# A change to a kernel

A Trainium2 kernel in raw Bass for eight cores. Each change is traced through the code before it is run; then its result is given, and at the end why.

## The inputs

The reference program's inputs, by name, type and shape, before any split over the cores:

~~~text
L0_attn_hidden_states: float32 [4, 4096, 1024]
L0_attn_norm_w: float32 [1024]
L0_attn_in_proj_w: float32 [4384, 1024]
L0_attn_conv_w: float32 [2304, 4]
L0_attn_conv_b: float32 [2304]
L0_attn_dt_bias: float32 [32]
L0_attn_A_log: float32 [32]
L0_attn_D: float32 [32]
L0_attn_ssm_norm_w: float32 [2048]
L0_attn_out_proj_w: float32 [1024, 2048]
L0_attn_post_norm_w: float32 [1024]
L0_attn_gate_w: float32 [2752, 1024]
L0_attn_up_w: float32 [2752, 1024]
L0_attn_down_w: float32 [1024, 2752]
L0_ffn_w_gate: int32 [3072, 1024]
L0_ffn_w_up: int32 [3072, 1024]
L0_ffn_w_down: int32 [1024, 3072]
~~~

## The kernel

This version passes the check below. Parts that the changes do not touch are left out, as marked.

~~~python
import contextlib
import numpy as np
import ml_dtypes
import concourse.bass as bass
import concourse.mybir as mybir
from concourse.bass_utils import run_bass_kernel_spmd
F32 = mybir.dt.float32
BF16 = mybir.dt.bfloat16
I32 = mybir.dt.int32
AF = mybir.ActivationFunctionType
ALU = mybir.AluOpType
AX = mybir.AxisListType
T = 2048
NTIL = T // 128
Q = 128
NCH = T // Q
NH, HPD, DS = 32, 64, 128
DM, DIN, CONV_DIM, DIP = 1024, 2048, 2304, 4384
NDC = DM // 128
NCC = CONV_DIM // 128
INTER1, INTER2 = 2752, 3072
EPS_LN, EPS_RMS = 1e-5, 1e-6
CLAMP = 30.0
CW = 2052
SCL = 1.0 / 127.0
FCONST_VALS = [1e-5, 1e-6, 1.0, 30.0, 0.0, 0.5, -1.0, 2.0]
OFF = {}
def _mk_off():
    o = 0
    for name, nbytes in [
            ("c_ssmw", 4096), ("c_postw", 2048), ("c_dexp", 4096), ("c_dtb", 128),
            ("c_A", 128), ("c_triu_f", 512), ("c_triu_b", 256), ("c_ident", 256),
            ("c_identf", 512), ("c_smask", 32), ("c_fconst", 32), ("c_convw", 320),
# ... lines 34 to 39 left out
        OFF[name] = o
# ... lines 41 to 44 left out
def ts(i, n=128):
    return slice(i * n, (i + 1) * n)
def build():
    nc = bass.Bass("TRN2", target_bir_lowering=False)
    es = contextlib.ExitStack()
    def din(name, shape, dtype=F32):
        return nc.dram_tensor(name, shape, dtype, kind="ExternalInput").ap()
    def dint(name, shape, dtype=F32):
        return nc.dram_tensor(name, shape, dtype, kind="Internal").ap()
    x_own, x_pre = din("x_own", [T, DM]), din("x_pre", [T, DM])
    w_in, w_out = din("w_in", [DM, DIP]), din("w_out", [DIN, DM])
    w_g1, w_u1 = din("w_g1", [DM, INTER1]), din("w_u1", [DM, INTER1])
    w_d1 = din("w_d1", [INTER1, DM])
    w_g2, w_u2 = din("w_g2", [DM, INTER2], I32), din("w_u2", [DM, INTER2], I32)
    w_d2 = din("w_d2", [INTER2, DM], I32)
# ... lines 60 to 67 left out
    out = nc.dram_tensor("out", [T, DM], F32, kind="ExternalOutput").ap()
    xn_dram = dint("xn_dram", [T, DM])
    sz_dram = dint("sz_dram", [T, DIN], BF16)
    xf_dram = dint("xf_dram", [128, NDC * T], BF16)
    xfp_dram = dint("xfp_dram", [128, NDC * T], BF16)
    h1_dram = dint("h1_dram", [T, DM])
# ... lines 74 to 76 left out
    arena = es.enter_context(nc.sbuf_tensor("ARENA", [128, OFF["END"]], mybir.dt.uint8))
    abase = nc.lookup_mloc(arena).addr
    P0 = es.enter_context(nc.psum_tensor("P0", [128, 2048], F32))
    P1 = es.enter_context(nc.psum_tensor("P1", [128, 1024], F32))
    PT = es.enter_context(nc.psum_tensor("PT", [128, 512], BF16))
    PS = es.enter_context(nc.psum_tensor("PS", [128, 512], F32))
    def cv(name, off, shape, dtype):
        return nc.alloc_sbuf_tensor_at(name, shape, dtype, offset=abase + off)
    def sem(name):
        return es.enter_context(nc.semaphore(name))
    c_ssmw = cv("c_ssmw", OFF["c_ssmw"], [128, DIN], BF16)
    c_postw = cv("c_postw", OFF["c_postw"], [128, DM], BF16)
    c_dexp = cv("c_dexp", OFF["c_dexp"], [128, DIN], BF16)
    c_dtb = cv("c_dtb", OFF["c_dtb"], [32, 1], F32)
    c_A = cv("c_A", OFF["c_A"], [32, 1], F32)
    c_triu_f = cv("c_triu_f", OFF["c_triu_f"], [128, 128], F32)
    c_triu_b = cv("c_triu_b", OFF["c_triu_b"], [128, 128], BF16)
    c_ident = cv("c_ident", OFF["c_ident"], [128, 128], BF16)
    c_identf = cv("c_identf", OFF["c_identf"], [128, 128], F32)
    c_smask = cv("c_smask", OFF["c_smask"], [128, 1], F32)
    c_fconst = cv("c_fconst", OFF["c_fconst"], [128, 8], F32)
    c_convw = cv("c_convw", OFF["c_convw"], [128, NCC * 4], F32)
# ... lines 99 to 105 left out
    dt2 = cv("dt2", OFF["dt2"], [32, 2 * T], F32)
# ... lines 107 to 109 left out
    with nc.Block() as block:
        @block.sync
        def _(e):
            for dst, src in ((c_dtb, dtb_bc), (c_triu_f, triu_f_h), (c_triu_b, triu_b_h),
                             (c_ident, ident_b_h), (c_identf, ident_f_h),
                             (c_smask, smask_h), (c_fconst, fconst_h), (c_A, alog_bc),
                             (c_convw, conv_w), (c_convb, conv_b), (nwcol, nwcol_h)):
                e.dma_start(dst[:, :], src).then_inc(k_ld, 16)
            e.wait_ge(k_ld, 16 * 11)
        @block.gpsimd
        def _(e):
            e.dma_start(c_ssmw[:, :], ssm_w_bc).then_inc(k_ldg, 16)
            e.dma_start(c_postw[:, :], post_w_bc).then_inc(k_ldg, 16)
            e.dma_start(c_dexp[:, :], d_exp_bc).then_inc(k_ldg, 16)
            e.wait_ge(k_ldg, 48)
        @block.scalar
        def _(e):
            e.wait_ge(k_ld, 16 * 11)
            e.activation(c_A[:, :], c_A[:, :], AF.Exp).then_inc(k_exp, 1)
        @block.vector
        def _(e):
            e.wait_ge(k_exp, 1)
            e.tensor_scalar_mul(c_A[:, :], c_A[:, :], -1.0)
# ... lines 133 to 172 left out
        def _(e):
            for k in range(NT2):
                e.wait_ge(a_x[k % 2], 16 * (k // 2 + 1))
                e.activation(A_q[k % 2][:, :], A_x[k % 2][:, :], AF.Square,
                             accum_out=A_ssq[:, k:k + 1]).then_inc(a_sq, 1)
            e.wait_ge(a_stv, 4)
            e.activation(A_scr[:, :], A_var[:, :], AF.Ln, bias=EPS_LN).then_inc(a_sta, 1)
            e.wait_ge(a_sta, 1)
            e.activation(rstdln[:, :], A_scr[:, :], AF.Exp, scale=-0.5).then_inc(a_sta, 1)
            e.wait_ge(a_stv, 6)
            e.activation(A_scr[:, :], A_scr[:, :], AF.Ln, bias=EPS_RMS).then_inc(a_sta, 1)
            e.wait_ge(a_sta, 3)
            e.activation(r1col[:, :], A_scr[:, :], AF.Exp, scale=-0.5).then_inc(a_sta, 1)
# ... lines 186 to 222 left out
        def _(e):
            for k in range(NT2):
                for d in range(NDC):
                    u = 8 * k + d
                    pp = P1[:, 0:128] if d % 2 == 0 else P1[:, 512:640]
                    if d == 0:
                        e.wait_ge(a_nrm, k + 1)
                    if u >= 2:
                        e.wait_ge(a_ev, u - 1)
                    e.transpose(pp, A_n[k % 2][:, ts(d)], c_identf[:, :]).then_inc(a_tr, 1)
            e.wait_ge(a_sta, 4)
            e.transpose(PS[0:32, 128:256], r1col[:, :], c_identf[:, :]).then_inc(a_rowtr, 1)
# ... lines 235 to 269 left out
    NU = 38
# ... lines 271 to 273 left out
        b_mm, b_ev, b_cv, b_si = sem(s + "mm"), sem(s + "ev"), sem(s + "cv"), sem(s + "si")
# ... lines 275 to 282 left out
            def _(e):
                e.dma_start(r1bc[:, :], bass.AP(row_dram.tensor, T if pre else 0,
                                                [[0, 128], [1, T]])).then_inc(b_r1, 16)
                if pre:
                    for n in range(4):
                        th = n % 2
                        if n:
                            e.wait_ge(b_mm, (0, 9, 18, 28)[n])
                        e.dma_start(
                            bass.AP(xfh, 0, [[NDC * 1024, 128], [1024, NDC], [1, 1024]]),
                            bass.AP(xfp_dram.tensor, th * 1024,
                                    [[NDC * T, 128], [T, NDC], [1, 1024]])).then_inc(b_x, 16)
# ... lines 295 to 479 left out
    def phase_C(pre):
        s = "cp_" if pre else "cm_"
        c_tr, c_ev = sem(s + "tr"), sem(s + "ev")
# ... lines 483 to 486 left out
            c_hs = sem(s + "hs")
# ... lines 488 to 497 left out
        with nc.Block() as block:
# ... lines 499 to 544 left out
                def transpose(q, src, dt_):
                    pp = (tsl_f if dt_ == F32 else tsl_b)[q]
                    ident = c_identf if dt_ == F32 else c_ident
                    np_, nf = src.shape[0], src.shape[1]
                    e.transpose(pp[0:nf, 0:np_], src, ident[0:np_, 0:np_]).then_inc(c_tr, 1)
                    n_tr[0] += 1
                    n_tr[1 + q] = n_tr[0]
# ... lines 552 to 633 left out
                def evict(q, dst, dt_):
                    pp = (tsl_f if dt_ == F32 else tsl_b)[q]
                    nf, np_ = dst.shape[0], dst.shape[1]
                    n_ev[0] += 1
                    e.wait_ge(c_tr, n_ev[0])
                    e.tensor_copy(dst, pp[0:nf, 0:np_]).then_inc(c_ev, 1)
# ... lines 640 to 767 left out
            def _(e):
                def stage_a(ch):
# ... lines 770 to 772 left out
                    if ch >= 2:
                        e.wait_ge(c_c1, ch - 1)
                    e.activation(gam[p][:, :], lamend[p][:, :], AF.Exp).then_inc(c_ag, 1)
                    if not pre:
                        if ch >= 2:
                            e.wait_ge(c_ez, ch - 1)
                        e.activation(pt[p][:, 0:NH], lam_tok[p][:, :], AF.Exp).then_inc(c_ap, 1)
                if not pre:
                    e.wait_ge(c_h, 16)
                    e.activation(H_bf[:, :], Hst[:, :], AF.Copy).then_inc(c_hb, 1)
                stage_a(0)
                for ch in range(NCH):
# ... lines 785 to 788 left out
                    for h in range(NH):
                        e.wait_ge(c_vd, ch * NH + h + 1)
                        e.activation(Est[h % 3][:, :], Est[h % 3][:, :],
                                     AF.Exp).then_inc(c_ee, 1)
                    e.wait_ge(c_xn[(ch + 1) % 2], 16 * ((ch + 1) // 2)) if ch else None
                    if ch:
# ... lines 795 to 800 left out
                    e.activation(cscr[:, :], y_acc[:, :], AF.Square,
                                 accum_out=ssq[:, :]).then_inc(c_rms, 1)
                    e.wait_ge(c_rms, 3 * ch + 1)
                    e.activation(ssq[:, :], ssq[:, :], AF.Ln, bias=EPS_RMS,
                                 scale=1.0 / DIN).then_inc(c_rms, 1)
                    e.wait_ge(c_rms, 3 * ch + 2)
                    e.activation(ssq[:, :], ssq[:, :], AF.Exp, scale=-0.5).then_inc(c_rms, 1)
                    if ch + 1 < NCH:
                        e.wait_ge(c_z, ch + 1)
# ... lines 810 to 814 left out
    def phase_ffn(first):
        s = "e_" if first else "f_"
        inter = INTER1 if first else INTER2
        nk = 22 if first else 24
        f_w, f_h = sem(s + "w"), [sem(s + "h0"), sem(s + "h1")]
        f_tr, f_ev = sem(s + "tr"), sem(s + "ev")
        if first:
            f_rms, f_hn = sem(s + "rms"), sem(s + "hn")
        else:
            f_xt = [sem(s + "xt0"), sem(s + "xt1")]
        f_gu, f_si, f_mul, f_dn = sem(s + "gu"), sem(s + "si"), sem(s + "mul"), sem(s + "dn")
        f_add, f_st = sem(s + "add"), [sem(s + "st0"), sem(s + "st1")]
        if first:
            wg = cv("wg1", OFF["R_C"], [128, NDC * inter], BF16)
            wu = cv("wu1", OFF["R_D"], [128, NDC * inter], BF16)
            wd = cv("wd1", OFF["R_D"] + 44032, [128, 22 * DM], BF16)
            hn = [cv(f"E_hn{p}", OFF["R_B"] + 8192 + p * 2048, [128, DM], BF16)
                  for p in range(2)]
            xt = [cv(f"E_hnT{p}", OFF["R_B"] + 12288 + p * 2048, [128, NDC * 128], BF16)
                  for p in range(2)]
            h2t = cv("E_h2t", OFF["R_B"] + 21888, [128, 22 * 128], BF16)
            sqs = cv("E_sqs", OFF["dt2"], [128, DM], F32)
            ssqE = cv("E_ssq", OFF["devscr"], [128, 2], F32)
            parts = [(0, 1024), (1024, 1024), (2048, 704)]
        else:
            wg = cv("wg2", OFF["R_C"], [128, NDC * inter], BF16)
            wu = cv("wu2", OFF["R_D"], [128, NDC * inter], BF16)
            wd = cv("wd2", OFF["R_D"] + 49152, [128, 21 * DM], BF16)
            wdb = cv("wd2b", OFF["dt2"], [128, 3 * DM], BF16)
            xt = [cv(f"F_xf{p}", OFF["c_ssmw"] + p * 2048, [128, NDC * 128], BF16)
                  for p in range(2)]
            xo = [cv(f"F_x{p}", OFF["R_B"] + 8192 + p * 4096, [128, DM], F32) for p in range(2)]
            h2t = cv("F_h3t", OFF["R_B"] + 22528, [128, 24 * 128], BF16)
            parts = [(0, 1024), (1024, 1024), (2048, 1024)]
        h1t = [cv(f"{s}h1{p}", OFF["R_B"] + p * 4096, [128, DM], F32) for p in range(2)]
        h2 = cv(s + "hh", OFF["R_B"] + 16384, [128, inter], BF16)
        tsl = [P1[:, 640:704].bitcast(BF16), PT[:, 256:384]]
        sl = [P0[:, 0:1024], P0[:, 1024:2048]]
        nfr = NDC if first else 0
        ntr = nfr + nk
        def kw(k):
            return min(128, inter - k * 128)
        def wdk(k, q):
            if first or k < 21:
                return wd[0:kw(k), k * DM + q * 512:k * DM + (q + 1) * 512]
            return wdb[:, (k - 21) * DM + q * 512:(k - 21) * DM + (q + 1) * 512]
        def tr_front(i):
            return 0 if i == 0 else nfr + (i - 1) * ntr
        def tr_hid(i):
            return nfr * min(i + 2, NTIL) + i * nk
        with nc.Block() as block:
            @block.gpsimd
            def _(e):
                wgh, wuh, wdh = (w_g1, w_u1, w_d1) if first else (w_g2, w_u2, w_d2)
                for dst, src in ((wg, wgh), (wu, wuh)):
                    e.dma_start(bass.AP(dst, 0, [[NDC * inter, 128], [inter, NDC], [1, inter]]),
                                bass.AP(src.tensor, 0, [[inter, 128], [128 * inter, NDC],
                                                        [1, inter]])).then_inc(f_w, 16)
                nd = 22 if first else 21
                e.dma_start(bass.AP(wd, 0, [[nd * DM, 128], [DM, 21], [1, DM]]),
                            bass.AP(wdh.tensor, 0, [[DM, 128], [128 * DM, 21], [1, DM]])
                            ).then_inc(f_w, 16)
                if first:
                    e.dma_start(bass.AP(wd, 21 * DM, [[22 * DM, 64], [1, DM]]),
                                bass.AP(wdh.tensor, 21 * 128 * DM, [[DM, 64], [1, DM]])
                                ).then_inc(f_w, 16)
                    for i in range(NTIL):
                        e.wait_ge(f_add, 2 * (i + 1))
                        e.dma_start(h1_dram[ts(i), :], h1t[i % 2][:, :]).then_inc(f_st[i % 2], 16)
                    e.wait_ge(f_st[0], 16 * (NTIL // 2))
                    e.wait_ge(f_st[1], 16 * (NTIL // 2))
                else:
                    e.dma_start(bass.AP(wdb, 0, [[3 * DM, 128], [DM, 3], [1, DM]]),
                                bass.AP(wdh.tensor, 21 * 128 * DM,
                                        [[DM, 128], [128 * DM, 3], [1, DM]])).then_inc(f_w, 16)
            @block.sync
            def _(e):
                if first:
                    for i in range(NTIL):
                        if i >= 2:
                            e.wait_ge(f_st[i % 2], 16 * (i // 2))
                        e.dma_start(h1t[i % 2][:, :], h1_dram[ts(i), :]).then_inc(f_h[i % 2], 16)
                    return
                for i in range(NTIL + 1):
                    if i < NTIL:
                        if i >= 2:
                            e.wait_ge(f_gu, 6 * (i - 1))
                        e.dma_start(xt[i % 2][:, :],
                                    bass.AP(xf_dram.tensor, i * 128,
                                            [[NDC * T, 128], [T, NDC], [1, 128]])
                                    ).then_inc(f_xt[i % 2], 16)
                    j = i - 1
                    if j >= 0:
                        p = j % 2
                        if j >= 2:
                            e.wait_ge(f_add, 3 * (j - 1))
                            e.dma_start(out[ts(j - 2), :], h1t[p][:, :]).then_inc(f_st[p], 16)
                            e.wait_ge(f_st[p], 16 * (j // 2))
                        e.dma_start(h1t[p][:, :], h1_dram[ts(j), :]).then_inc(f_h[p], 16)
                        e.dma_start(xo[p][:, :], x_own[ts(j), :]).then_inc(f_h[p], 16)
                for j in (NTIL - 2, NTIL - 1):
                    e.wait_ge(f_add, 3 * (j + 1))
                    e.dma_start(out[ts(j), :], h1t[j % 2][:, :]).then_inc(f_st[j % 2], 16)
                e.wait_ge(f_st[0], 16 * (NTIL // 2))
                e.wait_ge(f_st[1], 16 * (NTIL // 2))
            @block.tensor
            def _(e):
                n_tr = [0, 0, 0]
                def transpose(q, src):
                    np_, nf = src.shape[0], src.shape[1]
                    if n_tr[1 + q]:
                        e.wait_ge(f_ev, n_tr[1 + q])
                    e.transpose(tsl[q][0:nf, 0:np_], src, c_ident[0:np_, 0:np_]).then_inc(f_tr, 1)
                    n_tr[0] += 1
                    n_tr[1 + q] = n_tr[0]
                def front(i):
                    e.wait_ge(f_hn, i + 1)
                    for dc in range(NDC):
                        transpose(dc % 2, hn[i % 2][:, ts(dc)])
                e.wait_ge(f_w, 64)
                if first:
                    front(0)
                for i in range(NTIL):
                    for pi, (cb, cn) in enumerate(parts):
                        u = 3 * i + pi
                        for j, w in ((0, wg), (1, wu)):
                            if pi == 0 and j == 0:
                                if first:
                                    e.wait_ge(f_ev, tr_front(i) + NDC)
                                else:
                                    e.wait_ge(f_xt[i % 2], 16 * (i // 2 + 1))
                            if u:
                                if j == 0:
                                    e.wait_ge(f_si, u)
                                else:
                                    e.wait_ge(f_mul, u)
                            for dc in range(NDC):
                                xs = xt[i % 2][:, ts(dc)]
                                o = dc * inter + cb
                                e.matmul(sl[j][:, 0:512], xs, w[:, o:o + 512],
                                         start=(dc == 0), stop=(dc == NDC - 1))
                                mm = e.matmul(sl[j][:, 512:cn], xs, w[:, o + 512:o + cn],
                                              start=(dc == 0), stop=(dc == NDC - 1))
                            mm.then_inc(f_gu, 1)
                    if first and i + 1 < NTIL:
                        front(i + 1)
                    e.wait_ge(f_mul, 3 * (i + 1))
                    for k in range(nk):
                        transpose(k % 2, h2[:, k * 128:k * 128 + kw(k)])
                    e.wait_ge(f_ev, n_tr[0])
                    if i:
                        e.wait_ge(f_add, (2 if first else 3) * i)
                    for k in range(nk):
                        for q, pb in ((0, P1), (1, PS)):
                            mm = e.matmul(pb[:, 0:512], h2t[0:kw(k), ts(k)], wdk(k, q),
                                          start=(k == 0), stop=(k == nk - 1))
                    mm.then_inc(f_dn, 1)
            @block.scalar
            def _(e):
                def front(i):
                    p = i % 2
                    e.wait_ge(f_h[p], 16 * (i // 2 + 1))
                    if i >= 1:
                        e.wait_ge(f_rms, 3 * i)
                    if i >= 2:
                        e.wait_ge(f_hn, i - 1)
                    e.activation(sqs[:, :], h1t[p][:, :], AF.Square,
                                 accum_out=ssqE[:, p:p + 1]).then_inc(f_rms, 1)
                    e.wait_ge(f_rms, 3 * i + 1)
                    e.activation(ssqE[:, p:p + 1], ssqE[:, p:p + 1], AF.Ln, bias=EPS_RMS,
                                 scale=1.0 / DM).then_inc(f_rms, 1)
                    e.wait_ge(f_rms, 3 * i + 2)
                    e.activation(ssqE[:, p:p + 1], ssqE[:, p:p + 1], AF.Exp,
                                 scale=-0.5).then_inc(f_rms, 1)
                if first:
                    front(0)
                for i in range(NTIL):
                    for pi, (cb, cn) in enumerate(parts):
                        u = 3 * i + pi
                        e.wait_ge(f_gu, 2 * (u + 1))
                        if pi == 0 and i:
                            e.wait_ge(f_tr, tr_hid(i - 1) + nk)
                        e.activation(h2[:, cb:cb + cn], sl[0][:, 0:cn], AF.Silu,
                                     scale=1.0 if first else SCL).then_inc(f_si, 1)
                    if first and i + 1 < NTIL:
                        front(i + 1)
            @block.vector
            def _(e):
                n_ev = [0]
                def evict(q, dst):
                    nf, np_ = dst.shape[0], dst.shape[1]
                    n_ev[0] += 1
                    e.wait_ge(f_tr, n_ev[0])
                    e.tensor_copy(dst, tsl[q][0:nf, 0:np_]).then_inc(f_ev, 1)
                def front(i):
                    p = i % 2
                    e.wait_ge(f_rms, 3 * (i + 1))
                    if i >= 2:
                        e.wait_ge(f_tr, tr_front(i - 2) + NDC)
                    e.scalar_tensor_tensor(hn[p][:, :], h1t[p][:, :], ssqE[:, p:p + 1],
                                           c_postw[:, :], ALU.mult, ALU.mult).then_inc(f_hn, 1)
                    if i >= 2:
                        e.wait_ge(f_gu, 6 * (i - 1))
                    for dc in range(NDC):
                        evict(dc % 2, xt[p][:, ts(dc)])
                if first:
                    front(0)
                for i in range(NTIL):
                    p = i % 2
                    for pi, (cb, cn) in enumerate(parts):
                        u = 3 * i + pi
                        e.wait_ge(f_si, u + 1)
                        e.tensor_tensor(h2[:, cb:cb + cn], h2[:, cb:cb + cn], sl[1][:, 0:cn],
                                        ALU.mult).then_inc(f_mul, 1)
                    if first and i + 1 < NTIL:
                        front(i + 1)
                    if i:
                        e.wait_ge(f_dn, i)
                    for k in range(nk):
                        evict(k % 2, h2t[0:kw(k), ts(k)])
                    e.wait_ge(f_dn, i + 1)
                    if first:
                        e.wait_ge(f_h[p], 16 * (i // 2 + 1))
                        e.tensor_tensor(h1t[p][:, 0:512], h1t[p][:, 0:512], P1[:, 0:512],
                                        ALU.add).then_inc(f_add, 1)
                        e.tensor_tensor(h1t[p][:, 512:1024], h1t[p][:, 512:1024], PS[:, 0:512],
                                        ALU.add).then_inc(f_add, 1)
                    else:
                        e.wait_ge(f_h[p], 32 * (i // 2 + 1))
                        e.scalar_tensor_tensor(h1t[p][:, 0:512], P1[:, 0:512], SCL * SCL,
                                               h1t[p][:, 0:512], ALU.mult,
                                               ALU.add).then_inc(f_add, 1)
                        e.scalar_tensor_tensor(h1t[p][:, 512:1024], PS[:, 0:512], SCL * SCL,
                                               h1t[p][:, 512:1024], ALU.mult,
                                               ALU.add).then_inc(f_add, 1)
                        e.wait_ge(f_add, 3 * i + 2)
                        e.tensor_tensor(h1t[p][:, :], h1t[p][:, :], xo[p][:, :],
                                        ALU.add).then_inc(f_add, 1)
    phase_ffn(True)
    phase_ffn(False)
# ... lines 1055 to 1105 left out
~~~

## The check

Each version is built for the chip and then run in the instruction-level simulator with its race detector on. The run must end, and the outputs must be finite and agree with the reference within bounds. A version can fail by a data race, a semaphore race, a deadlock, NaN or inf, wrong values, a read of memory that it has not written, or a refusal by the build. The simulator fills memory that was never written with NaN and refuses most reads of bytes that still belong to an earlier tile. The race detector takes semaphore waits and drains, with what follows from them, as order. Queue order serves between TensorE's matmuls and transposes, except in the row-tile case below; on another engine it does not order a compute instruction's write after an earlier compute instruction's read, whatever the distance. It also counts as data races, when nothing orders them, two engines on one PSUM bank and 32-partition quadrant, reads included; two matmuls from different row tiles of one tiling mode into one bank and quadrant; and two Pool instructions in which different Q7 cores both read or both write the same 16 partitions, the cores being counted from each operand's start partition. A wait on an engine's compute instruction covers its earlier compute instructions. Most reads of SBUF or PSUM bytes last written under another tensor's name are refused, padding included.

## Change 1, to the kernel above

~~~diff
--- before.py
+++ after.py
@@ -28,9 +28,10 @@
 def _mk_off():
     o = 0
     for name, nbytes in [
-            ("c_ssmw", 4096), ("c_postw", 2048), ("c_dexp", 4096), ("c_dtb", 128),
-            ("c_A", 128), ("c_triu_f", 512), ("c_triu_b", 256), ("c_ident", 256),
-            ("c_identf", 512), ("c_smask", 32), ("c_fconst", 32), ("c_convw", 320),
+            ("c_postw", 2048), ("c_ident", 256), ("c_fconst", 32), ("h_ssq", 128),
+            ("c_ssmw", 4096), ("c_dexp", 4096), ("c_dtb", 128),
+            ("c_A", 128), ("c_triu_f", 512), ("c_triu_b", 256),
+            ("c_identf", 512), ("c_smask", 32), ("c_convw", 320),
             ("c_convb", 96), ("r1col", 128), ("rstdln", 128), ("meanb", 128),
             ("nwcol", 32), ("dt2", 16384), ("pads", 128), ("lam_tok", 256),
             ("lamT", 1024), ("gam", 256), ("wrow", 256), ("dtw", 256), ("pt", 256),
@@ -74,6 +75,8 @@
     hstate_dram = dint("hstate_dram", [128, DIN])
     row_dram = dint("row_dram", [1, 2 * T])
     lam_dram = dint("lam_dram", [1, NH * Q + 64])
+    s_dram = dint("s_dram", [T, DM])
+    hnT_dram = dint("hnT_dram", [128, NTIL * DM], BF16)
     arena = es.enter_context(nc.sbuf_tensor("ARENA", [128, OFF["END"]], mybir.dt.uint8))
     abase = nc.lookup_mloc(arena).addr
     P0 = es.enter_context(nc.psum_tensor("P0", [128, 2048], F32))
@@ -812,246 +815,282 @@
     phase_C(True)
     phase_B(False)
     phase_C(False)
-    def phase_ffn(first):
-        s = "e_" if first else "f_"
-        inter = INTER1 if first else INTER2
-        nk = 22 if first else 24
-        f_w, f_h = sem(s + "w"), [sem(s + "h0"), sem(s + "h1")]
-        f_tr, f_ev = sem(s + "tr"), sem(s + "ev")
-        if first:
-            f_rms, f_hn = sem(s + "rms"), sem(s + "hn")
-        else:
-            f_xt = [sem(s + "xt0"), sem(s + "xt1")]
-        f_gu, f_si, f_mul, f_dn = sem(s + "gu"), sem(s + "si"), sem(s + "mul"), sem(s + "dn")
-        f_add, f_st = sem(s + "add"), [sem(s + "st0"), sem(s + "st1")]
-        if first:
-            wg = cv("wg1", OFF["R_C"], [128, NDC * inter], BF16)
-            wu = cv("wu1", OFF["R_D"], [128, NDC * inter], BF16)
-            wd = cv("wd1", OFF["R_D"] + 44032, [128, 22 * DM], BF16)
-            hn = [cv(f"E_hn{p}", OFF["R_B"] + 8192 + p * 2048, [128, DM], BF16)
-                  for p in range(2)]
-            xt = [cv(f"E_hnT{p}", OFF["R_B"] + 12288 + p * 2048, [128, NDC * 128], BF16)
-                  for p in range(2)]
-            h2t = cv("E_h2t", OFF["R_B"] + 21888, [128, 22 * 128], BF16)
-            sqs = cv("E_sqs", OFF["dt2"], [128, DM], F32)
-            ssqE = cv("E_ssq", OFF["devscr"], [128, 2], F32)
-            parts = [(0, 1024), (1024, 1024), (2048, 704)]
-        else:
-            wg = cv("wg2", OFF["R_C"], [128, NDC * inter], BF16)
-            wu = cv("wu2", OFF["R_D"], [128, NDC * inter], BF16)
-            wd = cv("wd2", OFF["R_D"] + 49152, [128, 21 * DM], BF16)
-            wdb = cv("wd2b", OFF["dt2"], [128, 3 * DM], BF16)
-            xt = [cv(f"F_xf{p}", OFF["c_ssmw"] + p * 2048, [128, NDC * 128], BF16)
-                  for p in range(2)]
-            xo = [cv(f"F_x{p}", OFF["R_B"] + 8192 + p * 4096, [128, DM], F32) for p in range(2)]
-            h2t = cv("F_h3t", OFF["R_B"] + 22528, [128, 24 * 128], BF16)
-            parts = [(0, 1024), (1024, 1024), (2048, 1024)]
-        h1t = [cv(f"{s}h1{p}", OFF["R_B"] + p * 4096, [128, DM], F32) for p in range(2)]
-        h2 = cv(s + "hh", OFF["R_B"] + 16384, [128, inter], BF16)
-        tsl = [P1[:, 640:704].bitcast(BF16), PT[:, 256:384]]
-        sl = [P0[:, 0:1024], P0[:, 1024:2048]]
-        nfr = NDC if first else 0
-        ntr = nfr + nk
-        def kw(k):
-            return min(128, inter - k * 128)
-        def wdk(k, q):
-            if first or k < 21:
-                return wd[0:kw(k), k * DM + q * 512:k * DM + (q + 1) * 512]
-            return wdb[:, (k - 21) * DM + q * 512:(k - 21) * DM + (q + 1) * 512]
-        def tr_front(i):
-            return 0 if i == 0 else nfr + (i - 1) * ntr
-        def tr_hid(i):
-            return nfr * min(i + 2, NTIL) + i * nk
-        with nc.Block() as block:
-            @block.gpsimd
-            def _(e):
-                wgh, wuh, wdh = (w_g1, w_u1, w_d1) if first else (w_g2, w_u2, w_d2)
-                for dst, src in ((wg, wgh), (wu, wuh)):
-                    e.dma_start(bass.AP(dst, 0, [[NDC * inter, 128], [inter, NDC], [1, inter]]),
-                                bass.AP(src.tensor, 0, [[inter, 128], [128 * inter, NDC],
-                                                        [1, inter]])).then_inc(f_w, 16)
-                nd = 22 if first else 21
-                e.dma_start(bass.AP(wd, 0, [[nd * DM, 128], [DM, 21], [1, DM]]),
-                            bass.AP(wdh.tensor, 0, [[DM, 128], [128 * DM, 21], [1, DM]])
-                            ).then_inc(f_w, 16)
-                if first:
-                    e.dma_start(bass.AP(wd, 21 * DM, [[22 * DM, 64], [1, DM]]),
-                                bass.AP(wdh.tensor, 21 * 128 * DM, [[DM, 64], [1, DM]])
-                                ).then_inc(f_w, 16)
-                    for i in range(NTIL):
-                        e.wait_ge(f_add, 2 * (i + 1))
-                        e.dma_start(h1_dram[ts(i), :], h1t[i % 2][:, :]).then_inc(f_st[i % 2], 16)
-                    e.wait_ge(f_st[0], 16 * (NTIL // 2))
-                    e.wait_ge(f_st[1], 16 * (NTIL // 2))
+    NG, NK2, NK1 = 4, 24, 22
+    fo = OFF["c_ssmw"]
+    X2 = cv("F_x2", fo, [128, NDC * T], BF16)
+    X1 = cv("F_x1", fo, [128, NTIL * DM], BF16)
+    Hh = cv("F_h", fo + 32768, [128, NG * NK2 * 512], BF16)
+    WR = [cv(f"F_w{p}", fo + 131072 + p * 16384, [128, 8192], BF16) for p in range(2)]
+    WD = cv("F_wd", fo + 163840, [128, 16 * DM], BF16)
+    IO = [cv(f"F_io{p}", fo + 196608 + p * 4096, [128, DM], F32) for p in range(2)]
+    h1g = cv("F_h1g", fo + 163840, [128, 4 * DM], F32)
+    xpt = [cv(f"F_xp{p}", fo + 163840 + 16384 + p * 4096, [128, DM], F32) for p in range(2)]
+    hnb = [cv(f"F_hn{p}", fo + 163840 + 24576 + p * 2048, [128, DM], BF16) for p in range(2)]
+    hnT = [cv(f"F_hnT{p}", fo + 163840 + 28672 + p * 2048, [128, DM], BF16) for p in range(2)]
+    sqj = IO[0]
+    hssq = cv("F_ssq", OFF["h_ssq"], [128, 4], F32)
+    pairs = [P0[:, 0:1024], P0[:, 1024:2048], P1[:, 0:1024]]
+    PX = PS[:, 0:512].bitcast(BF16)
+    NU2, NU1 = NK2 * NG, NK1 * NG
+    NGR = 6
+    U0 = (0, NU2 + NTIL)
+    def kw1(k):
+        return min(128, INTER1 - k * 128)
+    def slot_of(n, g):
+        return (n * 7 + g) % 2
+    f_w0 = [sem(f"f_w0{j}") for j in range(4)]
+    f_ws = [sem("f_ws0"), sem("f_ws1")]
+    f_wd, f_wt = sem("f_wd"), sem("f_wt")
+    f_x2 = [sem(f"f_x2{j}") for j in range(NG)]
+    f_x1 = [sem(f"f_x1{j}") for j in range(NG)]
+    f_g, f_u, f_si, f_dn, f_rel = sem("f_g"), sem("f_u"), sem("f_si"), sem("f_dn"), sem("f_rel")
+    f_ld, f_st = [sem("f_ld0"), sem("f_ld1")], [sem("f_st0"), sem("f_st1")]
+    h_h1, h_x, h_ss = sem("h_h1"), [sem("h_x0"), sem("h_x1")], [sem("h_ss0"), sem("h_ss1")]
+    h_sq, h_r, h_hn, h_tr, h_ev = sem("h_sq"), sem("h_r"), sem("h_hn"), sem("h_tr"), sem("h_ev")
+    h_add, h_to = sem("h_add"), [sem("h_to0"), sem("h_to1")]
+    with nc.Block() as block:
+        @block.gpsimd
+        def _(e):
+            def group(n, g, s_, cnt, wgh, wuh, inter):
+                c0 = g * 512
+                cn = min(512, inter - c0)
+                for w, src in ((0, wgh), (4096, wuh)):
+                    e.dma_start(bass.AP(WR[s_], w, [[8192, 128], [512, NDC], [1, cn]]),
+                                bass.AP(src.tensor, c0, [[inter, 128], [128 * inter, NDC],
+                                                         [1, cn]])).then_inc(f_ws[s_], 16)
+            for j in range(4):
+                for w, src in ((0, w_g2), (4096, w_u2)):
+                    e.dma_start(bass.AP(WR[0], w + j * 128, [[8192, 128], [512, NDC], [1, 128]]),
+                                bass.AP(src.tensor, j * 128, [[INTER2, 128], [128 * INTER2, NDC],
+                                                              [1, 128]])).then_inc(f_w0[j], 16)
+            group(0, 1, 1, 0, w_g2, w_u2, INTER2)
+            for i in range(NTIL):
+                p = i % 2
+                if i % 4 == 0:
+                    e.wait_ge(h_h1, 16 * (i // 4 + 1))
+                e.wait_ge(h_x[p], 16 * (i // 2 + 1))
+                e.tensor_tensor(xpt[p][:, :], xpt[p][:, :], h1g[:, ts(i % 4, DM)],
+                                ALU.add).then_inc(h_add, 1)
+                g = 2 + i // 4
+                if i % 4 == 3 and g < 4:
+                    e.wait_ge(f_u, 16 * (g - 1))
+                    group(0, g, g % 2, 0, w_g2, w_u2, INTER2)
+            for p in range(2):
+                e.wait_ge(h_ss[p], 16 * (NTIL // 2))
+                e.wait_ge(h_to[p], 16 * (NTIL // 2))
+            e.wait_ge(h_hn, NTIL)
+            for q in range(2):
+                e.dma_start(bass.AP(WD, q * 8 * DM, [[16 * DM, 128], [DM, 8], [1, DM]]),
+                            bass.AP(w_d2.tensor, q * 8 * 128 * DM,
+                                    [[DM, 128], [128 * DM, 8], [1, DM]])).then_inc(f_wd, 16)
+            for g in (4, 5):
+                e.wait_ge(f_u, 16 * (g - 1))
+                group(0, g, g % 2, 0, w_g2, w_u2, INTER2)
+            e.wait_ge(f_u, 16 * 5)
+            e.dma_start(bass.AP(WR[0], 0, [[8192, 128], [DM, 8], [1, DM]]),
+                        bass.AP(w_d2.tensor, 16 * 128 * DM, [[DM, 128], [128 * DM, 8], [1, DM]])
+                        ).then_inc(f_wt, 16)
+            e.wait_ge(f_u, NU2)
+            group(1, 0, 1, 0, w_g1, w_u1, INTER1)
+            e.wait_ge(f_dn, NTIL)
+            group(1, 1, 0, 0, w_g1, w_u1, INTER1)
+            for q in range(2):
+                e.dma_start(bass.AP(WD, q * 8 * DM, [[16 * DM, 128], [DM, 8], [1, DM]]),
+                            bass.AP(w_d1.tensor, q * 8 * 128 * DM,
+                                    [[DM, 128], [128 * DM, 8], [1, DM]])).then_inc(f_wd, 16)
+            for g in range(2, NGR):
+                e.wait_ge(f_u, NU2 + 16 * (g - 1))
+                group(1, g, slot_of(1, g), 0, w_g1, w_u1, INTER1)
+            e.wait_ge(f_u, NU2 + 16 * 5)
+            e.dma_start(bass.AP(WR[1], 0, [[8192, 128], [DM, 5], [1, DM]]),
+                        bass.AP(w_d1.tensor, 16 * 128 * DM, [[DM, 128], [128 * DM, 5], [1, DM]])
+                        ).then_inc(f_wt, 16)
+            e.dma_start(bass.AP(WR[1], 5 * DM, [[8192, 64], [1, DM]]),
+                        bass.AP(w_d1.tensor, 21 * 128 * DM, [[DM, 64], [1, DM]])
+                        ).then_inc(f_wt, 16)
+            e.wait_ge(f_wt, 48)
+        @block.sync
+        def _(e):
+            for j in range(NG):
+                e.dma_start(bass.AP(X2, j * 512, [[NDC * T, 128], [T, NDC], [1, 512]]),
+                            bass.AP(xf_dram.tensor, j * 512, [[NDC * T, 128], [T, NDC], [1, 512]])
+                            ).then_inc(f_x2[j], 16)
+            for i in range(NTIL + 2):
+                p = i % 2
+                if i < NTIL:
+                    if i % 4 == 0:
+                        if i:
+                            e.wait_ge(h_hn, i)
+                            e.wait_ge(h_add, i)
+                        e.dma_start(h1g[:, :], bass.AP(h1_dram.tensor, i * 128 * DM,
+                                                       [[DM, 128], [128 * DM, 4], [1, DM]])
+                                    ).then_inc(h_h1, 16)
+                    if i >= 2:
+                        e.wait_ge(h_add, i - 1)
+                        e.dma_start(s_dram[ts(i - 2), :], xpt[p][:, :]).then_inc(h_ss[p], 16)
+                        e.wait_ge(h_ss[p], 16 * (i // 2))
+                    e.dma_start(xpt[p][:, :], x_own[ts(i), :]).then_inc(h_x[p], 16)
                 else:
-                    e.dma_start(bass.AP(wdb, 0, [[3 * DM, 128], [DM, 3], [1, DM]]),
-                                bass.AP(wdh.tensor, 21 * 128 * DM,
-                                        [[DM, 128], [128 * DM, 3], [1, DM]])).then_inc(f_w, 16)
-            @block.sync
-            def _(e):
-                if first:
-                    for i in range(NTIL):
-                        if i >= 2:
-                            e.wait_ge(f_st[i % 2], 16 * (i // 2))
-                        e.dma_start(h1t[i % 2][:, :], h1_dram[ts(i), :]).then_inc(f_h[i % 2], 16)
-                    return
+                    e.wait_ge(h_add, i - 1)
+                    e.dma_start(s_dram[ts(i - 2), :], xpt[p][:, :]).then_inc(h_ss[p], 16)
+                if i >= 2:
+                    j = i - 2
+                    e.wait_ge(h_ev, j + 1)
+                    e.dma_start(hnT_dram[:, ts(j, DM)], hnT[p][:, :]).then_inc(h_to[p], 16)
+            for p in range(2):
+                e.wait_ge(h_ss[p], 16 * (NTIL // 2))
+                e.wait_ge(h_to[p], 16 * (NTIL // 2))
+            for n in range(2):
+                dst = s_dram if n == 0 else out
                 for i in range(NTIL + 1):
+                    p = i % 2
                     if i < NTIL:
-                        if i >= 2:
-                            e.wait_ge(f_gu, 6 * (i - 1))
-                        e.dma_start(xt[i % 2][:, :],
-                                    bass.AP(xf_dram.tensor, i * 128,
-                                            [[NDC * T, 128], [T, NDC], [1, 128]])
-                                    ).then_inc(f_xt[i % 2], 16)
-                    j = i - 1
-                    if j >= 0:
-                        p = j % 2
-                        if j >= 2:
-                            e.wait_ge(f_add, 3 * (j - 1))
-                            e.dma_start(out[ts(j - 2), :], h1t[p][:, :]).then_inc(f_st[p], 16)
-                            e.wait_ge(f_st[p], 16 * (j // 2))
-                        e.dma_start(h1t[p][:, :], h1_dram[ts(j), :]).then_inc(f_h[p], 16)
-                        e.dma_start(xo[p][:, :], x_own[ts(j), :]).then_inc(f_h[p], 16)
-                for j in (NTIL - 2, NTIL - 1):
-                    e.wait_ge(f_add, 3 * (j + 1))
-                    e.dma_start(out[ts(j), :], h1t[j % 2][:, :]).then_inc(f_st[j % 2], 16)
-                e.wait_ge(f_st[0], 16 * (NTIL // 2))
-                e.wait_ge(f_st[1], 16 * (NTIL // 2))
-            @block.tensor
-            def _(e):
-                n_tr = [0, 0, 0]
-                def transpose(q, src):
-                    np_, nf = src.shape[0], src.shape[1]
-                    if n_tr[1 + q]:
-                        e.wait_ge(f_ev, n_tr[1 + q])
-                    e.transpose(tsl[q][0:nf, 0:np_], src, c_ident[0:np_, 0:np_]).then_inc(f_tr, 1)
-                    n_tr[0] += 1
-                    n_tr[1 + q] = n_tr[0]
-                def front(i):
-                    e.wait_ge(f_hn, i + 1)
-                    for dc in range(NDC):
-                        transpose(dc % 2, hn[i % 2][:, ts(dc)])
-                e.wait_ge(f_w, 64)
-                if first:
-                    front(0)
+                        if n * NTIL + i >= 2:
+                            e.wait_ge(f_st[p], 16 * (8 * n + i // 2))
+                        e.dma_start(IO[p][:, :], s_dram[ts(i), :]).then_inc(f_ld[p], 16)
+                    if n == 0 and i in (0, 1, 2, 3):
+                        if i == 0:
+                            e.wait_ge(f_u, NU2)
+                        e.dma_start(X1[:, ts(i, 4 * DM)], hnT_dram[:, ts(i, 4 * DM)]
+                                    ).then_inc(f_x1[i], 16)
+                    if i:
+                        e.wait_ge(f_rel, U0[n] + (NU2, NU1)[n] + i)
+                        e.dma_start(dst[ts(i - 1), :], IO[1 - p][:, :]).then_inc(f_st[1 - p], 16)
+            for p in range(2):
+                e.wait_ge(f_st[p], 16 * NTIL)
+        @block.tensor
+        def _(e):
+            def norm_tile(i):
+                p = i % 2
+                e.wait_ge(h_hn, i + 1)
+                if i:
+                    e.wait_ge(h_ev, i)
+                for dc in range(NDC):
+                    mm = e.transpose(PX[:, ts(dc)], hnb[p][:, ts(dc)], c_ident[:, :])
+                mm.then_inc(h_tr, 1)
+            for n in range(2):
+                nk = (NK2, NK1)[n]
+                for k in range(nk):
+                    w = WR[slot_of(n, k // 4)]
+                    kw = 128 if n == 0 else kw1(k)
+                    if n == 0 and k < 4:
+                        e.wait_ge(f_w0[k], 32)
+                    elif k % 4 == 0:
+                        g = k // 4
+                        s_ = slot_of(n, g)
+                        cnt = ((0, 1, 1, 2, 2, 3), (4, 3, 5, 4, 6, 5))[n][g]
+                        e.wait_ge(f_ws[s_], 32 * cnt)
+                    for tg in range(NG):
+                        v = k * NG + tg
+                        u = U0[n] + v
+                        pr = pairs[u % 3]
+                        if k == 0:
+                            e.wait_ge((f_x2, f_x1)[n][tg], 16)
+                        if u >= 3:
+                            e.wait_ge(f_rel, u - 2)
+                        for j, sm in ((0, f_g), (1, f_u)):
+                            for dc in range(NDC):
+                                o = j * 4096 + dc * 512 + (k % 4) * 128
+                                if n == 0:
+                                    xs = X2[:, dc * T + tg * 512:dc * T + (tg + 1) * 512]
+                                else:
+                                    xs = bass.AP(X1, tg * 4 * DM + dc * 128,
+                                                 [[NTIL * DM, 128], [DM, 4], [1, 128]])
+                                mm = e.matmul(pr[0:kw, ts(j, 512)], w[:, o:o + kw], xs,
+                                              start=(dc == 0), stop=(dc == NDC - 1))
+                            mm.then_inc(sm, 1)
+                        if n == 0 and v % 12 in (6, 7, 8, 9) and v < 48:
+                            norm_tile(v // 12 * 4 + v % 12 - 6)
                 for i in range(NTIL):
-                    for pi, (cb, cn) in enumerate(parts):
-                        u = 3 * i + pi
-                        for j, w in ((0, wg), (1, wu)):
-                            if pi == 0 and j == 0:
-                                if first:
-                                    e.wait_ge(f_ev, tr_front(i) + NDC)
-                                else:
-                                    e.wait_ge(f_xt[i % 2], 16 * (i // 2 + 1))
-                            if u:
-                                if j == 0:
-                                    e.wait_ge(f_si, u)
-                                else:
-                                    e.wait_ge(f_mul, u)
-                            for dc in range(NDC):
-                                xs = xt[i % 2][:, ts(dc)]
-                                o = dc * inter + cb
-                                e.matmul(sl[j][:, 0:512], xs, w[:, o:o + 512],
-                                         start=(dc == 0), stop=(dc == NDC - 1))
-                                mm = e.matmul(sl[j][:, 512:cn], xs, w[:, o + 512:o + cn],
-                                              start=(dc == 0), stop=(dc == NDC - 1))
-                            mm.then_inc(f_gu, 1)
-                    if first and i + 1 < NTIL:
-                        front(i + 1)
-                    e.wait_ge(f_mul, 3 * (i + 1))
+                    u = U0[n] + nk * NG + i
+                    pr = pairs[u % 3]
+                    if i == 0:
+                        e.wait_ge(f_wd, 32 * (n + 1))
+                        e.wait_ge(f_wt, 16 if n == 0 else 48)
+                    if i % 4 == 0:
+                        e.wait_ge(f_rel, U0[n] + (nk - 1) * NG + i // 4 + 1)
+                    e.wait_ge(f_rel, u - 2)
                     for k in range(nk):
-                        transpose(k % 2, h2[:, k * 128:k * 128 + kw(k)])
-                    e.wait_ge(f_ev, n_tr[0])
-                    if i:
-                        e.wait_ge(f_add, (2 if first else 3) * i)
-                    for k in range(nk):
-                        for q, pb in ((0, P1), (1, PS)):
-                            mm = e.matmul(pb[:, 0:512], h2t[0:kw(k), ts(k)], wdk(k, q),
+                        kw = 128 if n == 0 else kw1(k)
+                        o = ((i // 4) * NK2 + k) * 512 + (i % 4) * 128
+                        hs = Hh[0:kw, o:o + 128]
+                        wsrc, wo = (WD, k * DM) if k < 16 else (WR[n], (k - 16) * DM)
+                        for q in range(2):
+                            mm = e.matmul(pr[:, ts(q, 512)], hs,
+                                          wsrc[0:kw, wo + q * 512:wo + (q + 1) * 512],
                                           start=(k == 0), stop=(k == nk - 1))
                     mm.then_inc(f_dn, 1)
-            @block.scalar
-            def _(e):
-                def front(i):
-                    p = i % 2
-                    e.wait_ge(f_h[p], 16 * (i // 2 + 1))
-                    if i >= 1:
-                        e.wait_ge(f_rms, 3 * i)
-                    if i >= 2:
-                        e.wait_ge(f_hn, i - 1)
-                    e.activation(sqs[:, :], h1t[p][:, :], AF.Square,
-                                 accum_out=ssqE[:, p:p + 1]).then_inc(f_rms, 1)
-                    e.wait_ge(f_rms, 3 * i + 1)
-                    e.activation(ssqE[:, p:p + 1], ssqE[:, p:p + 1], AF.Ln, bias=EPS_RMS,
-                                 scale=1.0 / DM).then_inc(f_rms, 1)
-                    e.wait_ge(f_rms, 3 * i + 2)
-                    e.activation(ssqE[:, p:p + 1], ssqE[:, p:p + 1], AF.Exp,
-                                 scale=-0.5).then_inc(f_rms, 1)
-                if first:
-                    front(0)
-                for i in range(NTIL):
-                    for pi, (cb, cn) in enumerate(parts):
-                        u = 3 * i + pi
-                        e.wait_ge(f_gu, 2 * (u + 1))
-                        if pi == 0 and i:
-                            e.wait_ge(f_tr, tr_hid(i - 1) + nk)
-                        e.activation(h2[:, cb:cb + cn], sl[0][:, 0:cn], AF.Silu,
-                                     scale=1.0 if first else SCL).then_inc(f_si, 1)
-                    if first and i + 1 < NTIL:
-                        front(i + 1)
-            @block.vector
-            def _(e):
-                n_ev = [0]
-                def evict(q, dst):
-                    nf, np_ = dst.shape[0], dst.shape[1]
-                    n_ev[0] += 1
-                    e.wait_ge(f_tr, n_ev[0])
-                    e.tensor_copy(dst, tsl[q][0:nf, 0:np_]).then_inc(f_ev, 1)
-                def front(i):
-                    p = i % 2
-                    e.wait_ge(f_rms, 3 * (i + 1))
-                    if i >= 2:
-                        e.wait_ge(f_tr, tr_front(i - 2) + NDC)
-                    e.scalar_tensor_tensor(hn[p][:, :], h1t[p][:, :], ssqE[:, p:p + 1],
-                                           c_postw[:, :], ALU.mult, ALU.mult).then_inc(f_hn, 1)
-                    if i >= 2:
-                        e.wait_ge(f_gu, 6 * (i - 1))
-                    for dc in range(NDC):
-                        evict(dc % 2, xt[p][:, ts(dc)])
-                if first:
-                    front(0)
+        @block.scalar
+        def _(e):
+            for n in range(2):
+                for v in range((NU2, NU1)[n]):
+                    k, tg = divmod(v, NG)
+                    u = U0[n] + v
+                    kw = 128 if n == 0 else kw1(k)
+                    if n == 0 and v < 48:
+                        g, j = divmod(v, 12)
+                        if j < 4:
+                            if j == 0:
+                                e.wait_ge(h_h1, 16 * (g + 1))
+                                if g:
+                                    e.wait_ge(h_hn, 4 * g)
+                            if g + j:
+                                e.wait_ge(h_sq, 4 * g + j)
+                            e.activation(sqj[:, :], h1g[:, ts(j, DM)], AF.Square,
+                                         accum_out=hssq[:, j:j + 1]).then_inc(h_sq, 1)
+                        elif j == 4:
+                            e.wait_ge(h_sq, 4 * (g + 1))
+                            e.activation(hssq[:, :], hssq[:, :], AF.Ln, bias=EPS_RMS,
+                                         scale=1.0 / DM).then_inc(h_r, 1)
+                            e.wait_ge(h_r, 2 * g + 1)
+                            e.activation(hssq[:, :], hssq[:, :], AF.Exp,
+                                         scale=-0.5).then_inc(h_r, 1)
+                    o = (tg * NK2 + k) * 512
+                    e.wait_ge(f_g, NU2 * n + v + 1)
+                    e.activation(Hh[0:kw, o:o + 512], pairs[u % 3][0:kw, 0:512], AF.Silu,
+                                 scale=SCL if n == 0 else 1.0).then_inc(f_si, 1)
+        @block.vector
+        def _(e):
+            def norm_scale(i):
+                p = i % 2
+                if i % 4 == 0:
+                    e.wait_ge(h_r, 2 * (i // 4 + 1))
+                if i >= 2:
+                    e.wait_ge(h_tr, i - 1)
+                e.scalar_tensor_tensor(hnb[p][:, :], h1g[:, ts(i % 4, DM)],
+                                       hssq[:, i % 4:i % 4 + 1], c_postw[:, :],
+                                       ALU.mult, ALU.mult).then_inc(h_hn, 1)
+            def norm_out(i):
+                p = i % 2
+                e.wait_ge(h_tr, i + 1)
+                if i >= 2:
+                    e.wait_ge(h_to[p], 16 * (i // 2))
+                e.tensor_copy(hnT[p][:, :], PX).then_inc(h_ev, 1)
+            for n in range(2):
+                nk = (NK2, NK1)[n]
+                for v in range(nk * NG):
+                    k, tg = divmod(v, NG)
+                    u = U0[n] + v
+                    kw = 128 if n == 0 else kw1(k)
+                    o = (tg * NK2 + k) * 512
+                    if n == 0 and v < 49:
+                        g, j = divmod(v, 12)
+                        if 5 <= j < 9:
+                            norm_scale(4 * g + j - 5)
+                        if 8 <= j < 12:
+                            norm_out(4 * g + j - 8)
+                    e.wait_ge(f_u, NU2 * n + v + 1)
+                    e.wait_ge(f_si, NU2 * n + v + 1)
+                    e.tensor_tensor(Hh[0:kw, o:o + 512], Hh[0:kw, o:o + 512],
+                                    pairs[u % 3][0:kw, 512:1024], ALU.mult).then_inc(f_rel, 1)
                 for i in range(NTIL):
                     p = i % 2
-                    for pi, (cb, cn) in enumerate(parts):
-                        u = 3 * i + pi
-                        e.wait_ge(f_si, u + 1)
-                        e.tensor_tensor(h2[:, cb:cb + cn], h2[:, cb:cb + cn], sl[1][:, 0:cn],
-                                        ALU.mult).then_inc(f_mul, 1)
-                    if first and i + 1 < NTIL:
-                        front(i + 1)
-                    if i:
-                        e.wait_ge(f_dn, i)
-                    for k in range(nk):
-                        evict(k % 2, h2t[0:kw(k), ts(k)])
-                    e.wait_ge(f_dn, i + 1)
-                    if first:
-                        e.wait_ge(f_h[p], 16 * (i // 2 + 1))
-                        e.tensor_tensor(h1t[p][:, 0:512], h1t[p][:, 0:512], P1[:, 0:512],
-                                        ALU.add).then_inc(f_add, 1)
-                        e.tensor_tensor(h1t[p][:, 512:1024], h1t[p][:, 512:1024], PS[:, 0:512],
-                                        ALU.add).then_inc(f_add, 1)
-                    else:
-                        e.wait_ge(f_h[p], 32 * (i // 2 + 1))
-                        e.scalar_tensor_tensor(h1t[p][:, 0:512], P1[:, 0:512], SCL * SCL,
-                                               h1t[p][:, 0:512], ALU.mult,
-                                               ALU.add).then_inc(f_add, 1)
-                        e.scalar_tensor_tensor(h1t[p][:, 512:1024], PS[:, 0:512], SCL * SCL,
-                                               h1t[p][:, 512:1024], ALU.mult,
-                                               ALU.add).then_inc(f_add, 1)
-                        e.wait_ge(f_add, 3 * i + 2)
-                        e.tensor_tensor(h1t[p][:, :], h1t[p][:, :], xo[p][:, :],
-                                        ALU.add).then_inc(f_add, 1)
-    phase_ffn(True)
-    phase_ffn(False)
+                    u = U0[n] + nk * NG + i
+                    e.wait_ge(f_dn, NTIL * n + i + 1)
+                    e.wait_ge(f_ld[p], 16 * (8 * n + i // 2 + 1))
+                    e.scalar_tensor_tensor(IO[p][:, :], pairs[u % 3],
+                                           SCL * SCL if n == 0 else 1.0, IO[p][:, :], ALU.mult,
+                                           ALU.add).then_inc(f_rel, 1)
     es.close()
     return nc
 def prep_inputs(full, core):
~~~

### Trace

1. The diff, hunk by hunk.
 - `_mk_off`: moves `c_postw`, `c_ident`, `c_fconst` and a new `h_ssq` ahead of `c_ssmw`. Only offsets change.
 - DRAM: adds `s_dram` [T, DM] and `hnT_dram` [128, NTIL*DM] BF16.
 - Removes `phase_ffn` and both its calls.
 - New tensors start at `fo = OFF["c_ssmw"]`: `X2`/`X1` (aliased), `Hh`, two `WR` slots, `WD`, two `IO`; `h1g`, `xpt`, `hnb`, `hnT` overlay `WD`. PSUM: three `pairs` over P0/P1, `PX` on PS.
 - New semaphores `f_*` and `h_*`.
 - Pool: weight groups and the `xpt + h1g` adds.
 - Sync: loads, `s_dram`/`hnT_dram` stores, `IO` traffic.
 - TensorE: gate/up units, `norm_tile`, down matmuls. ScalarE: squares, rstd, Silu. VectorE: `norm_scale`, `norm_out`, multiplies, final adds.

2. Space. The kept head is 2048+256+32+128 = 2464 bytes (the tail of `_mk_off` is partly left out). The highest new tensor is `IO[1]`, ending at `fo + 196608 + 8192` = `fo` + 204800, so 207264 bytes from the arena base. Against about 208 KiB usable (212992) the gap is 5728 bytes, before any other allocation outside the arena. `END` is in a left-out line, so nothing more can be formed.
 Inside: `X2` is 8*2048*2 = 32768; `Hh` is 4*24*512*2 = 98304, ending at 131072; `WR` ends at 163840; `WD` takes 32768, ending at 196608. `hnT[1]` ends at 163840+28672+4096 = 196608. These fit with no unintended overlap.

3. Operands. `PX` is 1024 BF16 = 2048 bytes, one bank, and a bf16 transpose writes even, aligned runs of 128. Each gate/up matmul writes 512 fp32, one bank. Pool's `tensor_tensor` has only SBUF operands. `norm_scale` has two SBUF tensors from partition 0. No refusal follows from these lines.

4. Weight slots. Do the `cnt` tables match? For n=0, slot 1 receives g=1,3,5 and slot 0 receives g=2,4 (g=0 comes through `f_w0`): counts 1,1,2,2,3, as in `(0, 1, 1, 2, 2, 3)`. For n=1, `slot_of(1, 0)` is 1: slot 1 counts 4,5,6 and slot 0 counts 3,4,5, as in `(4, 3, 5, 4, 6, 5)`. Group 2 overwrites slot 0 after `f_u` 16, when k=0..3 are done; group 3 waits 32, group 4 waits 48. The n=1 tail in `WR[1]` waits NU2+80, after group 4's sixteen units. Closed by `e.wait_ge(f_u, 16 * (g - 1))` and its n=1 counterpart.

5. `IO[0]` doubles as `sqj`. Could the first `IO[0]` load overtake a square? Sync first waits for all `h_to`; each such store waits `h_ev`, which leads back through `h_tr`, `h_hn`, `h_r` to `h_sq`. Ordered. `hssq` columns 0..3 are all written before the Ln reads `hssq[:, :]`, and a new group's square waits `h_hn` 4*g.

6. First units by hand, n=0. ScalarE at v=0..3 squares tiles 0..3; v=4 does Ln and Exp, so `h_r` is 2. TensorE issues unit u after `f_rel` u-2. VectorE releases units 0..4, giving `f_rel` 5.
 At v=5 VectorE runs `norm_scale(0)` (`h_r` 2 satisfied), `h_hn` becomes 1; v=6 runs `norm_scale(1)`, `h_hn` 2.
 At v=7, `norm_scale(2)` waits `h_tr` 1. That is `norm_tile(0)`, issued by TensorE after unit 6. It waits `h_hn` 1 and, as i=0, no `h_ev`. Unit 6 needs `f_rel` 4, already there. So `h_tr` becomes 1, `norm_scale(2)` runs, `h_hn` is 3, and VectorE finishes unit 7 once TensorE has issued it (`f_rel` 5, available).

7. v=8 on VectorE has j=8, which is in both ranges: `if 5 <= j < 9:` calls `norm_scale(3)` first, then `if 8 <= j < 12:` calls `norm_out(0)`. What does `norm_scale(3)` need? `e.wait_ge(h_tr, i - 1)` with i=3 is `h_tr` 2, which is the increment of `norm_tile(1)`, the reader of `hnb[1]`.

8. What does `norm_tile(1)` need? TensorE calls it after unit 7 (`v % 12 in (6, 7, 8, 9)`, tile 7-6 = 1). It waits `h_hn` 2, satisfied, and then `if i: e.wait_ge(h_ev, i)`, that is `h_ev` 1, because the single `PX` bank must be emptied of tile 0. The only increment of `h_ev` is in `norm_out`: `e.tensor_copy(hnT[p][:, :], PX).then_inc(h_ev, 1)`. The first one is `norm_out(0)`.

9. Can `norm_out(0)` run earlier? Its first and only call is at v=8, g=0, after `norm_scale(3)` in VectorE's program. The wait in `norm_scale(3)` stands ahead of it in VectorE's stream, and VectorE's queue is strict FIFO as the Trainium skill states, so nothing behind it overtakes. The cycle: VectorE stands at `h_tr` >= 2 with `h_tr` = 1; TensorE stands at `h_ev` >= 1 with `h_ev` = 0; the increment of `h_ev` is behind VectorE's wait. No other engine increments either semaphore.

10. Does anything depend on timing here? `h_tr` gets exactly one increment per `norm_tile`, on its last transpose, so it cannot reach 2 by another route. DMA speed does not matter. All schedules arrive at this state if everything earlier completes.

11. Anything that fails earlier? Up to v=8, Pool has added tiles at most 0..3 and waits `f_u` 16 or a tile load. Sync at i=2 waits `h_ev` 1 to store `hnT` tile 0 and stops there too. PSUM before that: pair u%3 is reused only after `f_rel` u-2, and PS is written by TensorE tile 0 alone. `X2` loads are separately awaited on `f_x2[tg]`. `h1g` is read by ScalarE, VectorE and Pool only, after `h_h1`; VectorE inherits it through `h_r`. No race is found in these trips.

12. Remaining places, briefly. `X1` overwrites `X2` only after `f_u` NU2; the `hnT_dram` layout (tile-major, 128 per dc) agrees with the `X1` access `[[NTIL * DM, 128], [DM, 4], [1, 128]]`. `WD` loads wait the `h_ss`, `h_to` and `h_hn` totals. These are never reached.

13. Weighing. The cycle at v=8 is certain on every schedule and comes within the first group of tiles, ahead of the later phases. The forecast is a deadlock: VectorE in `norm_scale(3)` against TensorE in `norm_tile(1)`, with `norm_out(0)` placed behind the former. What remains uncertain is the left-out offset table, which could only produce a build failure first.

Verdict before the run: it deadlocks (chance of passing: 2 in 100).

### Result

The version deadlocked.

~~~text
DeadlockException: Deadlock detected!
simulate(): machine quiescent with 5 timeline(s) still parked — deadlock:
  Core 0: PE waits for DVE, DVE waits for PE.
  Core 0: PE is stuck at I-16158 (EventSemaphore, just before kernel.py:969): h_ev (Sem235) is 0 and must be >= 1. DVE I-21290 (TensorCopy, kernel.py:1068) would add 1, but comes 3 instructions after I-21287, where DVE is stuck; 15 more instructions would add to it.
  Core 0: DVE is stuck at I-21287 (EventSemaphore, just before kernel.py:1060): h_tr (Sem234) is 1 and must be >= 2. PE I-16166 (Matmult, kernel.py:969) would add 1, but comes 8 instructions after I-16158, where PE is stuck; 14 more instructions would add to it.
  Core 0: ACT is stuck at I-20862 (EventSemaphore, just before kernel.py:1050): f_g (Sem217) is 8 and must be >= 9. PE I-16176 (Matmult, kernel.py:999) would add 1, but comes 18 instructions after I-16158, where PE is stuck; 175 more instructions would add to it.
  Core 0: SP is stuck at I-15773 (EventSemaphore, just before kernel.py:939): h_ev (Sem235) is 0 and must be >= 1. DVE I-21290 (TensorCopy, kernel.py:1068) would add 1, but comes 3 instructions after I-21287, where DVE is stuck; 15 more instructions would add to it.
  Core 0: PL is stuck at I-15686 (EventSemaphore, just before kernel.py:872): h_x1 (Sem228) is 16 and must be >= 32. SP I-15778 (DMACopy, kernel.py:932) would add 16, but comes 5 instructions after I-15773, where SP is stuck; 6 more instructions would add to it.
~~~

## Trying a fix

Steps 7 to 9 found it: at v=8 VectorE's norm_scale(3) holds I-21287 at h_tr 1, needing 2, while TensorE's norm_tile(1) holds I-16158 at h_ev 0. norm_out(0), which increments h_ev, stands behind I-21287. It has to be issued before norm_scale(3).

~~~diff
--- before.py
+++ after.py
@@ -1076,8 +1076,8 @@
                     if n == 0 and v < 49:
                         g, j = divmod(v, 12)
+                        if 8 <= j < 12:
+                            norm_out(4 * g + j - 8)
                         if 5 <= j < 9:
                             norm_scale(4 * g + j - 5)
-                        if 8 <= j < 12:
-                            norm_out(4 * g + j - 8)
                     e.wait_ge(f_u, NU2 * n + v + 1)
                     e.wait_ge(f_si, NU2 * n + v + 1)
~~~

At j=8 norm_out(4g) needs only norm_tile(4g), so h_ev rises, norm_tile(4g+1) runs and norm_scale(4g+3) gets its h_tr count. Only j=8 changes, in all four groups, and both buffer-reuse waits stay. The h_to waits are met by stores two tiles back, and Pool's f_u 16 and 32 come before the tiles that need them. The risk is a fault in the down or second pass, which the deadlock hid; recounting their waits shows none. Chance of passing: 88 in 100.

The patched version passed the check.

The run confirms that the swap ends the cycle and that the later phases meet the bounds in the simulator (the patched version was not run on a chip). It cures the fault: no wait is added or removed. The forecast's "norm_out(4g) needs only norm_tile(4g)" holds for tile 0; from tile 2 on `norm_out` also waits on `h_to[p]`. By count, `if 6 <= j < 10:` with `norm_scale(4 * g + j - 6)` would serve too; that was not run.

## Why change 1 failed

The deciding rule comes from the code: a count that stands behind a wait on the same queue cannot satisfy what that wait depends on. The removed `front(i)` on VectorE scaled one tile and then made all its `evict` calls before the next tile's scale, so its drains never stood behind a newer tile's wait. The Trainium skill's page on PSUM gives VectorE's queue as strict FIFO, so a chip would hang too (not run).

The trace in hindsight. Steps 7 to 9 decided it. `f_g` 8 agrees with step 8's placing of TensorE after unit 7. Step 11's stop of sync at `h_ev` 1 is confirmed; its alternative for Pool settles as the tile load, since `h_x1` is 16 of 32, so Pool was waiting for tile 3. The doubt in steps 2 and 13 about the left-out offset table is settled: the version was built and simulated. Step 12's later places lie beyond the stop in that run; the patched version ran them and passed.

To carry over. When pipeline stages are interleaved in one in-order loop and share a single buffer, write out each engine's call order for a trip in which two stages overlap, and check that the drain of the older tile precedes any wait for a newer tile's use of that buffer.
